# A change to a kernel

A Trainium2 kernel in Tile for eight cores. Each change is traced through the code before it is run; then its result is given, and at the end why.

## The reference

~~~python
import numpy as np
import jax
import jax.numpy as jnp
def _softmax(x, axis=-1):
    return jax.nn.softmax(x, axis=axis)
def _gelu(x):
    return jax.nn.gelu(x, approximate=True)
def _silu(x):
    return jax.nn.silu(x)
def _sigmoid(x):
    return jax.nn.sigmoid(x)
def _layernorm(x, axis=-1, eps=1e-05):
    m = jnp.mean(x, axis=axis, keepdims=True)
    v = jnp.var(x, axis=axis, keepdims=True)
    return (x - m) / jnp.sqrt(v + eps)
def _scatter_add(tgt, idx, src, axis=0):
    return tgt.at[idx].add(src)
def _segment_sum(src, seg, n):
    return jax.ops.segment_sum(src, seg, n)
kernel_name = 'mk_adaln_d1_jaxref_r4_23281b'
def setup_float32(seed: int=0):
    np.random.seed(seed)
    _w = jnp.asarray
    def _L0_attn_setup():
        import jax, jax.numpy as jnp
        import numpy as np
        B, T, C = (64, 64, 256)
        N_HEAD, HEAD_SIZE, KV_RANK = (16, 64, 128)
        BLOCK_SIZE = 64
        key = jax.random.key(0)
        ks = jax.random.split(key, 5)
        HD = N_HEAD * HEAD_SIZE
        def init(k, shape):
            fan_in = shape[0]
            bound = 1.0 / np.sqrt(fan_in)
            return jax.random.uniform(k, shape, jnp.float32, -bound, bound)
        return {'x': jax.random.normal(ks[0], (B, T, C), jnp.float32), 'w_kv_down': init(ks[1], (C, KV_RANK)), 'w_kv_up': init(ks[2], (KV_RANK, 2 * HD)), 'w_q': init(ks[3], (C, HD)), 'w_out': init(ks[4], (HD, C))}
    _L0_attn_in = _L0_attn_setup()
    def _L0_ffn_setup():
        import jax, jax.numpy as jnp
        import numpy as np
        E, K, D, F = (8, 2, 256, 1024)
        EPS = 1e-06
        B, S = (2, 256)
        key = jax.random.key(0)
        ks = jax.random.split(key, 6)
        s_in = 1.0 / np.sqrt(D)
        s_mid = 1.0 / np.sqrt(F)
        return {'x': jax.random.normal(ks[0], (B, S, D), dtype=jnp.float32), 'Wg': jax.random.normal(ks[1], (D, E), dtype=jnp.float32) * s_in, 'gamma': jnp.ones((E, D), dtype=jnp.float32), 'beta': jnp.zeros((E, D), dtype=jnp.float32), 'W1': jax.random.normal(ks[2], (E, D, F), dtype=jnp.float32) * s_in, 'b1': jnp.zeros((E, F), dtype=jnp.float32), 'W2': jax.random.normal(ks[3], (E, F, D), dtype=jnp.float32) * s_mid, 'b2': jnp.zeros((E, D), dtype=jnp.float32)}
    _L0_ffn_in = _L0_ffn_setup()
    _L0_c = _w((lambda *s: np.random.randn(*s).astype(np.float32) * 0.05)(4, 256))
    _L0_wmod = _w((lambda *s: np.random.randn(*s).astype(np.float32) * 0.05)(256, 6 * 256) * 256 ** (-0.5))
    _d = {'L0_attn_x': _L0_attn_in['x'], 'L0_attn_w_kv_down': _L0_attn_in['w_kv_down'], 'L0_attn_w_kv_up': _L0_attn_in['w_kv_up'], 'L0_attn_w_q': _L0_attn_in['w_q'], 'L0_attn_w_out': _L0_attn_in['w_out'], 'L0_ffn_Wg': _L0_ffn_in['Wg'], 'L0_ffn_gamma': _L0_ffn_in['gamma'], 'L0_ffn_beta': _L0_ffn_in['beta'], 'L0_ffn_W1': _L0_ffn_in['W1'], 'L0_ffn_b1': _L0_ffn_in['b1'], 'L0_ffn_W2': _L0_ffn_in['W2'], 'L0_ffn_b2': _L0_ffn_in['b2'], 'L0_c': _L0_c, 'L0_wmod': _L0_wmod}
    _x0 = _d['L0_attn_x']
    _d['L0_attn_x'] = jax.random.normal(jax.random.fold_in(jax.random.key(0), 1), (4, 1024, 256), dtype=_x0.dtype)
    del _x0
    return _d
def reference_float32(L0_attn_x, L0_attn_w_kv_down, L0_attn_w_kv_up, L0_attn_w_q, L0_attn_w_out, L0_ffn_Wg, L0_ffn_gamma, L0_ffn_beta, L0_ffn_W1, L0_ffn_b1, L0_ffn_W2, L0_ffn_b2, L0_c, L0_wmod):
    def _L0_attn_ref(x, w_kv_down, w_kv_up, w_q, w_out):
        import jax, jax.numpy as jnp
        import numpy as np
        B, T, C = (64, 64, 256)
        N_HEAD, HEAD_SIZE, KV_RANK = (16, 64, 128)
        BLOCK_SIZE = 64
        Bx, Tx, Cx = x.shape
        HD = N_HEAD * HEAD_SIZE
        latent_kv = x @ w_kv_down
        kv = latent_kv @ w_kv_up
        k, v = (kv[..., :HD], kv[..., HD:])
        k = k.reshape(Bx, Tx, N_HEAD, HEAD_SIZE)
        v = v.reshape(Bx, Tx, N_HEAD, HEAD_SIZE)
        q = (x @ w_q).reshape(Bx, Tx, N_HEAD, HEAD_SIZE)
        scale = HEAD_SIZE ** (-0.5)
        att = jnp.einsum('bqhd,bkhd->bhqk', q, k) * scale
        causal = jnp.tril(jnp.ones((Tx, Tx), dtype=bool))
        att = jnp.where(causal, att, -jnp.inf)
        att = jax.nn.softmax(att, axis=-1)
        y = jnp.einsum('bhqk,bkhd->bqhd', att, v)
        y = y.reshape(Bx, Tx, HD)
        return y @ w_out
    def _L0_ffn_ref(x, Wg, gamma, beta, W1, b1, W2, b2):
        import jax, jax.numpy as jnp
        import numpy as np
        E, K, D, F = (8, 2, 256, 1024)
        EPS = 1e-06
        B, S = (2, 256)
        orig_shape = x.shape
        xf = x.reshape(-1, orig_shape[-1])
        scores = xf @ Wg
        w, idx = jax.lax.top_k(scores, K)
        w = jax.nn.softmax(w, axis=-1)
        mu = jnp.mean(xf, axis=-1, keepdims=True)
        var = jnp.var(xf, axis=-1, keepdims=True)
        xhat = (xf - mu) * jax.lax.rsqrt(var + EPS)
        normed = xhat[None, :, :] * gamma[:, None, :] + beta[:, None, :]
        h = jax.nn.relu(jnp.einsum('end,edf->enf', normed, W1) + b1[:, None, :])
        out = jnp.einsum('enf,efd->end', h, W2) + b2[:, None, :] + xf[None, :, :]
        cw = jnp.sum(w[..., None] * jax.nn.one_hot(idx, E, dtype=w.dtype), axis=1)
        y = jnp.einsum('ne,end->nd', cw, out)
        return y.reshape(orig_shape)
    x = L0_attn_x
    mod = (_silu(L0_c) @ L0_wmod).reshape(L0_c.shape[0], 6, 1, -1)
    sa, ca, ga, sb, cb, gb = (mod[:, 0], mod[:, 1], mod[:, 2], mod[:, 3], mod[:, 4], mod[:, 5])
    ga = (2 * (ga >= 0) - 1) * jnp.maximum(jnp.abs(ga), 0.25)
    gb = (2 * (gb >= 0) - 1) * jnp.maximum(jnp.abs(gb), 0.25)
    h = _layernorm(x, axis=-1) * (1 + ca) + sa
    x = x + ga * _L0_attn_ref(h, L0_attn_w_kv_down, L0_attn_w_kv_up, L0_attn_w_q, L0_attn_w_out)
    h = _layernorm(x, axis=-1) * (1 + cb) + sb
    x = x + gb * _L0_ffn_ref(h, L0_ffn_Wg, L0_ffn_gamma, L0_ffn_beta, L0_ffn_W1, L0_ffn_b1, L0_ffn_W2, L0_ffn_b2)
    return x
_drawn_inputs = setup_float32
def setup_float32(seed=0):
    import zlib
    import numpy as np
    out = dict(_drawn_inputs(seed))
    spreads = {'L0_ffn_gamma': (1.0, 0.6),
     'L0_ffn_beta': (0.0, 2.0),
     'L0_ffn_b1': (0.0, 2.0),
     'L0_ffn_b2': (0.0, 2.0)}
    factors = {'L0_attn_w_kv_down': 8.0,
     'L0_attn_w_kv_up': 8.0,
     'L0_attn_w_q': 8.0,
     'L0_attn_w_out': 8.0,
     'L0_ffn_Wg': 6.883,
     'L0_ffn_W1': 8.0,
     'L0_ffn_W2': 6.395}
    for name, (base, spread) in spreads.items():
        noise = np.random.default_rng([zlib.crc32(name.encode()), seed]).standard_normal(out[name].shape)
        drawn = base * np.exp(spread * noise) if base else spread * noise
        out[name] = jnp.asarray(drawn.astype(out[name].dtype))
    for name, factor in factors.items():
        out[name] = (out[name] * factor).astype(out[name].dtype)
    return out
def setup_inputs():
    return {k: jnp.asarray(v).astype(jnp.bfloat16) for k, v in setup_float32(0).items()}
def reference(**inputs):
    out = reference_float32(**{k: v.astype(jnp.float32) for k, v in inputs.items()})
    return jax.tree.map(lambda v: v.astype(jnp.bfloat16), out)
~~~

## The kernel

This version passes the check below. Parts that the changes do not touch are left out, as marked.

~~~python
from contextlib import ExitStack
import numpy as np
import concourse.bass as bass
import concourse.tile as tile
from concourse import mybir
F32 = mybir.dt.float32
F16 = mybir.dt.float16
BF = mybir.dt.bfloat16
U32 = mybir.dt.uint32
AF = mybir.ActivationFunctionType
ALU = mybir.AluOpType
AXX = mybir.AxisListType.X
P = 128
C = 112
def input_shard_spec():
    return {
        "L0_attn_x": (("core_a", "core_b"), None, None),
        "L0_c": (("core_a", "core_b"), None),
    }
def kernel(tc, ins, outs):
    nc = tc.nc
    x = ins["L0_attn_x"]
# ... lines 23 to 28 left out
    for a in range(64):
        pat[a, 0:P] = 1.0 if a == 0 else np.where(np.arange(P) // 2 == a, 32768.0, 0.0)
        pat[a, P:2 * P] = 0.0 if a == 0 else np.where(np.arange(P) % 64 < a, -32768.0, 0.0)
    pat_d = nc.inline_tensor(pat, name="pat_d")
    flag_np = np.ones((8, P), np.float32)
# ... lines 34 to 36 left out
    with es:
        sb = es.enter_context(tc.sbuf_pool(name="const", bufs=1))
        ps = es.enter_context(tc.psum_pool(name="ps", bufs=1))
        def psS(name):
            return ps.tile([P, 512], F32, name=name, tag="S", bufs=4)
        def psT(name):
            return ps.tile([P, 512], F32, name=name, tag="T", bufs=2)
        bankY = ps.tile([P, 512], F32, name="bankY")
        bankM = ps.tile([P, 512], F32, name="bankM")
        turn = {"Y": 0, "M": 0}
        def psY(name):
            turn["Y"] ^= 1
            return bankY[:, 256 * turn["Y"]:256 * turn["Y"] + 256]
        def psM(name, dt=F32):
            turn["M"] ^= 1
            v = bankM[:, 256 * turn["M"]:256 * turn["M"] + 256]
            return v if dt == F32 else v.bitcast(dt)
        es1 = ExitStack()
        at = es1.enter_context(tc.sbuf_pool(name="attn", bufs=1))
        es2 = ExitStack()
        fr = es2.enter_context(tc.sbuf_pool(name="front", bufs=1, side="right"))
        xs_t = [fr.tile([P, 2, 256], BF, name=f"xs{i}") for i in range(4)]
        wmod = fr.tile([P, 2, 1536], BF, name="wmod")
        wq = fr.tile([P, 2, 1024], BF, name="wq")
        wup = fr.tile([P, 2048], BF, name="wup")
        wdn = fr.tile([P, 2, 128], BF, name="wdn")
        vec = sb.tile([P, P], BF, name="vec")
        idf = sb.tile([P, P], F32, name="idf")
        flag = sb.tile([P, 1], F32, name="flag")
        patt = sb.tile([P, 2 * P], F16, name="patt")
        wo = at.tile([P, 8, 256], BF, name="wo")
        wg = sb.tile([P, 2, 8], BF, name="wg")
        b2 = sb.tile([8, 256], BF, name="b2")
        xo = sb.tile([P, 4, 256], BF, name="xo")
        tri = sb.tile([P, P], F16, name="tri")
# ... lines 72 to 85 left out
        def late_loads():
            nc.sync.dma_start(out=xs_t[1][:], in_=x[0, bass.ds(par + 255, 256), :].rearrange("(k p) c -> p k c", p=P))
            nc.sync.dma_start(out=wmod[:, :, 512:1536], in_=ins["L0_wmod"][:, 512:1536].rearrange("(k p) f -> p k f", p=P))
            nc.sync.dma_start(out=wo[:], in_=ins["L0_attn_w_out"].rearrange("(k p) f -> p k f", p=P))
            for i in range(2, 4):
                nc.sync.dma_start(out=xs_t[i][:], in_=x[0, bass.ds(par + (256 * i - 1), 256), :].rearrange("(k p) c -> p k c", p=P))
            nc.sync.dma_start(
                out=xo[:],
                in_=x[0].rearrange("(i r two) c -> r i two c", two=2, r=P)[:, :, bass.ds(par, 1), :].rearrange("r i o c -> r i (o c)"),
            )
            nc.sync.dma_start(out=tri[:], in_=tri_d[:, :])
            nc.sync.dma_start(out=wg[:], in_=ins["L0_ffn_Wg"].rearrange("(k p) f -> p k f", p=P))
            nc.sync.dma_start(out=b2[:], in_=ins["L0_ffn_b2"][:, :])
        wsrc = fr.tile([P, 512], F16, name="wsrc")
        nc.vector.memset(wsrc[:], 0.0)
        idh = sb.tile([P, P], F16, name="idh")
        idb = sb.tile([P, P], BF, name="idb")
        ones = sb.tile([P, P], F16, name="ones")
# ... lines 104 to 106 left out
        mhalf = sb.tile([P, 4], F32, name="mhalf")
        nc.gpsimd.memset(mhalf[:], -0.5)
        neg = sb.tile([P, 512], BF, name="neg")
# ... lines 110 to 112 left out
        iot = sb.tile([P, 8], F32, name="iot")
        nc.gpsimd.iota(iot[:], pattern=[[1, 8]], base=0, channel_multiplier=0, allow_small_or_imprecise_dtypes=True)
        iotC = sb.tile([P, C], F16, name="iotC")
        nc.gpsimd.iota(iotC[:], pattern=[[1, C]], base=-1024, channel_multiplier=0, allow_small_or_imprecise_dtypes=True)
        Pt = at.tile([P, 4, 1024], BF, name="Pt")
        nc.gpsimd.memset(Pt[:, :, 0:64], 0.0)
        def rstd(dst, var, eps):
            nc.gpsimd.tensor_scalar(out=dst, in0=var, scalar1=eps, scalar2=None, op0=ALU.add)
            nc.gpsimd.tensor_tensor(out=dst, in0=dst, in1=mhalf[:, 0:dst.shape[-1]], op=ALU.pow)
# ... lines 122 to 128 left out
        vT = sb.tile([P, 98], F32, name="vT")
        nc.vector.tensor_copy(vT[:], pv[:, 0:98])
        sc = sb.tile([P, 2], F32, name="sc")
# ... lines 132 to 134 left out
        scb = sb.tile([P, 2], F16, name="scb")
# ... lines 136 to 140 left out
        modc = sb.tile([P, 4], F32, name="modc")
        nc.vector.tensor_copy(modc[:, 0:2], pm[:, 0:2])
        nc.vector.tensor_scalar(out=modc[:, 2:4], in0=pm[:, 2:4], scalar1=1.0, scalar2=None, op0=ALU.add)
        modr = sb.tile([P, 4, 256], F32, name="modr")
        ga, sbm, cbm, gb = (modr[:, j, :] for j in range(4))
        wog = at.tile([P, 8, 256], F16, name="wog")
        b2g = sb.tile([8, 256], F16, name="b2g")
        scr = sb.tile([P, 2, P], F16, name="scr")
        def mod_row(j):
            def f():
                s0 = (512, 768, 1024, 1280)[j]
                if j == 0:
                    for k in range(2):
                        nc.gpsimd.tensor_copy(scr[:, k, :], scb[:, k:k + 1].to_broadcast([P, P]))
                pr = psM("pr")
                for k in range(2):
                    nc.tensor.matmul(pr[:], scr[:, k, :], wmod[:, k, s0:s0 + 256], start=(k == 0), stop=(k == 1))
                if j in (0, 3):
                    sg = at.tile([P, 256], F32, name="sg")
                    nc.vector.tensor_scalar(out=sg[:], in0=pr[:], scalar1=0.0, scalar2=2.0, op0=ALU.is_ge, op1=ALU.mult)
                    nc.scalar.activation(modr[:, j, :], pr[:], AF.Abs)
                    nc.gpsimd.tensor_scalar(out=modr[:, j, :], in0=modr[:, j, :], scalar1=0.25, scalar2=None, op0=ALU.max)
                    nc.vector.scalar_tensor_tensor(out=modr[:, j, :], in0=sg[:], scalar=-1.0, in1=modr[:, j, :], op0=ALU.add, op1=ALU.mult)
                elif j == 2:
                    nc.vector.tensor_scalar(out=modr[:, j, :], in0=pr[:], scalar1=1.0, scalar2=None, op0=ALU.add)
                else:
                    nc.scalar.copy(modr[:, j, :], pr[:])
                if j == 0:
                    for k in range(8):
                        nc.gpsimd.tensor_tensor(out=wog[:, k, :], in0=wo[:, k, :], in1=ga, op=ALU.mult)
                if j == 3:
                    nc.gpsimd.tensor_tensor(out=b2g[:], in0=b2[:], in1=modr[0:8, 3, :], op=ALU.mult)
            return f
        KP = at.tile([P, 8, 1024], F16, name="KP")
        ka = at.tile([P, 16, 1024], F16, name="ka")
        V = at.tile([P, 8, 16, 65], F16, name="V")
        nc.gpsimd.memset(V[:, 1:8, :, 64:65], 1.0)
        qab = [at.tile([P, 8, P], F16, name=f"qa{n}") for n in range(3)]
        for n in range(3):
            nc.vector.tensor_copy(qab[n][64:128, :, :], patt[64:128, P:2 * P].unsqueeze(1).to_broadcast([64, 8, P]))
        QPs, qas, ysbs = {}, {}, {}
        def front(i):
            xs = xs_t[i]
            xn = fr.tile([P, 2, 256], F16, name="xn", bufs=2)
            hT = fr.tile([P, 2, 256], F16, name="hT", bufs=2)
            lat = fr.tile([P, 256], F16, name="lat", bufs=2)
            QP = at.tile([P, 8, P], F16, name="QP", bufs=2)
            QPs[i] = QP
            for hf in range(2):
                qas[i, hf] = qab[(2 * i + hf) % 3]
            def f0():
                st = fr.tile([P, 2, 6], F32, name="st", bufs=2)
                mv = fr.tile([P, 2, 2], F32, name="mv", bufs=2)
                rs = fr.tile([P, 2], F32, name="rs", bufs=2)
                for k in range(2):
                    nc.vector.bn_stats(st[:, k, :], xs[:, k, :])
                    nc.vector.bn_aggr(mv[:, k, :], st[:, k, :])
                rstd(rs[:], mv[:, :, 1], 1e-5)
                for k in range(2):
                    nc.vector.tensor_scalar(out=xn[:, k, :], in0=xs[:, k, :], scalar1=mv[:, k, 0:1], scalar2=rs[:, k:k + 1],
                                            op0=ALU.subtract, op1=ALU.mult)
                for k in range(2):
                    o = 256 * i + 128 * k
                    (nc.vector if i == 0 else nc.gpsimd).tensor_copy(
                        ka[64:128, :, o:o + 128], patt[64:128, 0:P].unsqueeze(1).to_broadcast([64, 16, P]))
            def f1():
                pt = psM("pt", F16)
                for c in range(2):
                    for k in range(2):
                        nc.tensor.transpose(pt[:, 256 * c + 128 * k:256 * c + 128 * k + 128], xn[:, k, 128 * c:128 * c + 128], idh[:])
                nc.vector.tensor_scalar(out=hT[:, 0, :], in0=pt[:, 0:256], scalar1=modc[:, 2:3], scalar2=modc[:, 0:1], op0=ALU.mult, op1=ALU.add)
                nc.scalar.activation(hT[:, 1, :], pt[:, 256:512], AF.Identity, bias=modc[:, 1:2], scale=modc[:, 3:4])
            def f2():
                pl = psM("pl")
                for c in range(2):
                    nc.tensor.matmul(pl[:], wdn[:, c, :], hT[:, c, :], start=(c == 0), stop=(c == 1))
                nc.scalar.copy(lat[:], pl[:])
            def fq(g):
                def f():
                    hTo = [hT[:, c, :].rearrange("p (n two) -> p n two", two=2)[:, :, 1] for c in range(2)]
                    pq = psS("pq")
                    for hq in range(4):
                        hp = 4 * g + hq
                        for c in range(2):
                            nc.tensor.matmul(pq[:, 128 * hq:128 * hq + 128], wq[:, c, 128 * hp:128 * hp + 128], hTo[c], start=(c == 0), stop=(c == 1))
                    nc.scalar.mul(QP[:, 4 * g:4 * g + 4, :].rearrange("p h q -> p (h q)"), pq[:], 0.125)
                return f
            def qdma(hf):
                def f():
                    for s in range(2):
                        nc.sync.dma_start(out=qas[i, hf][0:64, s::2, :], in_=QP[64 * s:64 * s + 64, 4 * hf:4 * hf + 4, :])
                return f
            def fk(g):
                def f():
                    pk = psS("pk")
                    for hq in range(2):
                        hp = 2 * g + hq
                        nc.tensor.matmul(pk[:, 256 * hq:256 * hq + 256], wup[:, 128 * hp:128 * hp + 128], lat[:], start=True, stop=True)
                    nc.scalar.copy(KP[:, 2 * g:2 * g + 2, 256 * i:256 * i + 256], pk[:].rearrange("p (h t) -> p h t", h=2))
                    if g % 2 == 1:
                        for s in range(2):
                            nc.sync.dma_start(out=ka[0:64, 4 * (g - 1) + s:4 * g + 4:2, 256 * i:256 * i + 256],
                                              in_=KP[64 * s:64 * s + 64, 2 * g - 2:2 * g + 2, 256 * i:256 * i + 256])
                return f
            def fv(k, n):
                def f():
                    kb = 2 * i + k
                    pvv = psS("pvv")
                    nc.tensor.matmul(pvv[:], lat[:, 128 * k:128 * k + 128], wup[:, 1024 + 512 * n:1536 + 512 * n], start=True, stop=True)
                    src = pvv[:].rearrange("p (h d) -> p h d", d=64)
                    if kb == 0:
                        nc.scalar.activation(V[:, kb, 8 * n:8 * n + 8, 0:64], src, AF.Copy, scale=flag[:, 0:1])
                        if n == 0:
                            nc.vector.tensor_scalar(out=V[:, 0, :, 64], in0=ones[:, 0:16], scalar1=flag[:, 0:1], scalar2=None, op0=ALU.mult)
                    else:
                        nc.scalar.copy(V[:, kb, 8 * n:8 * n + 8, 0:64], src)
                return f
            return [f0, f1, f2, fk(0), fk(1), fq(0), fk(2), fk(3), fq(1), qdma(0)], [qdma(1)] + [fv(k, n) for n in range(2) for k in range(2)]
        def maxp(i, hf):
            n = 256 * (i + 1)
            st = {}
            def pair(j):
                def f():
                    QP = QPs[i]
                    if j == 0:
                        st["mg"] = at.tile([P, 8], F32, name="mg", bufs=2)
                        st["ma"] = at.tile([P, 8], F32, name="ma", bufs=2)
                    mg, ma = st["mg"], st["ma"]
                    hp = 4 * hf + j
                    banks = [(0, n)] if n <= 512 else [(0, n - 512), (n - 512, 512)]
                    for bi, (n0, w) in enumerate(banks):
                        sm = [psS("sm0"), psS("sm1")]
                        for s in range(2):
                            nc.tensor.matmul(sm[s][:, 0:w], QP[64 * s:64 * s + 64, hp, :],
                                             KP[64 * s:64 * s + 64, hp, n0:n0 + w], start=True, stop=True)
                        for s in range(2):
                            h = 2 * j + s
                            if bi + 1 < len(banks):
                                nc.vector.tensor_reduce(out=ma[:, h:h + 1], in_=sm[s][:, 0:w], axis=AXX, op=ALU.max)
                            else:
                                jk = at.tile([P, 512], BF, name="jk", bufs=1)
                                nc.vector.tensor_tensor_reduce(out=jk[:, 0:w], in0=sm[s][:, 0:w], in1=neg[:, 512 - w:512], scale=1.0,
                                                               scalar=(-3e38 if len(banks) == 1 else ma[:, h:h + 1]),
                                                               op0=ALU.add, op1=ALU.max, accum_out=mg[:, h:h + 1])
                return f
            def fin():
                pmt = psM("pmt")
                nc.tensor.transpose(pmt[0:8, 0:128], st["mg"][:], idf[:])
                mt = at.tile([8, P], F16, name="mt", bufs=2)
                nc.vector.tensor_scalar(out=mt[:], in0=pmt[0:8, 0:128], scalar1=-1.0, scalar2=None, op0=ALU.mult)
                nc.sync.dma_start(out=qas[i, hf][64:65, :, :].rearrange("o h t -> o (h t)"), in_=mt[:])
            return [pair(j) for j in range(4)] + [fin]
        slot = [0]
        pend = []
        def attn_steps(i, hf):
            if hf == 0:
                ysbs[i] = at.tile([P, 1024], F16, name="ysb", bufs=2)
# ... lines 298 to 300 left out
            def step(hx):
                def f():
                    qa = qas[i, hf]
                    segs = [(2 * i + 1, 64)] + [(kb, 128) for kb in range(2 * i + 1)]
                    banks = [segs[0:4], segs[4:]] if i > 1 else [segs]
                    s0 = slot[0]
                    slot[0] = (slot[0] + per) % 4
                    off = 64
                    for bank in banks:
                        sT = psT("sT")
                        col = 0
                        for u in range(per):
                            hl = hx + u
                            h = 8 * hf + hl
                            for kb, w in bank:
                                kk = slice(128 * kb, 128 * kb + 128)
                                if kb == 2 * i + 1:
                                    nc.tensor.matmul(sT[:, col:col + 64], ka[:, h, kk], qa[:, hl, 64:128], start=True, stop=True)
                                elif kb == 2 * i:
                                    nc.tensor.matmul(sT[:, col:col + 64], ka[:, h, kk], qa[:, hl, 0:64], start=True, stop=True)
                                    nc.tensor.matmul(sT[:, col + 64:col + 128], ka[0:65, h, kk], qa[0:65, hl, 64:128], start=True, stop=True)
                                else:
                                    nc.tensor.matmul(sT[:, col:col + 128], ka[0:65, h, kk], qa[0:65, hl, :], start=True, stop=True)
                                col += w
                        wid = col // per
                        if per == 1:
                            nc.scalar.activation(Pt[:, s0, off:off + wid], sT[:, 0:wid], AF.Exp)
                        else:
                            nc.scalar.activation(Pt[:, s0:s0 + per, off:off + wid], sT[:, 0:col].rearrange("p (u w) -> p u w", u=per), AF.Exp)
                        off += wid
                    def pvmm():
                        for u in range(per):
                            hl = hx + u
                            h = 8 * hf + hl
                            g = hl // 3
                            g0, gn = 3 * g, min(3, 8 - 3 * g)
                            if hl == g0:
                                yps[g] = psY("yp")
                            yp = yps[g]
                            c0 = 65 * (hl - g0)
                            for n, kb in enumerate([2 * i + 1] + list(range(2 * i + 1))):
                                nc.tensor.matmul(yp[:, c0:c0 + 65], Pt[:, s0 + u, 128 * n:128 * n + 128], V[:, kb, h, :],
                                                 start=(n == 0), stop=(n == 2 * i + 1))
                            if hl == g0 + gn - 1:
                                yv = yp[:, 0:65 * gn].rearrange("p (h d) -> p h d", d=65)
                                rl = at.tile([P, 3], F32, name="rl", bufs=3)
                                nc.vector.reciprocal(rl[:, 0:gn], yv[:, :, 64])
                                h0 = 512 * hf + 64 * g0
                                nc.vector.tensor_tensor(out=ysb[:, h0:h0 + 64 * gn].rearrange("p (h d) -> p h d", d=64), in0=yv[:, :, 0:64],
                                                        in1=rl[:, 0:gn].unsqueeze(2).to_broadcast([P, gn, 64]), op=ALU.mult)
                    while pend:
                        pend.pop(0)()
                    pend.append(pvmm)
                return f
            return [step(hx) for hx in range(0, 8, per)]
        def flush():
            while pend:
                pend.pop(0)()
        rr = sb.tile([P, 4, 256], F32, name="rr")
        xh = sb.tile([P, 4, 256], F16, name="xh")
        csum = sb.tile([P, 8], F32, name="csum")
        cwh = sb.tile([P, 4, 8], F16, name="cwh")
        selh = sb.tile([P, 4, 8], F16, name="selh")
        posm = sb.tile([P, 4, 8], F32, name="posm")
        cwT = sb.tile([8, 4, P], F16, name="cwT")
        mine = sb.tile([P, 4, 256], BF, name="mine")
        def wg_colsum():
            pg = psM("pgs")
            for c in range(2):
                nc.tensor.matmul(pg[:, 0:8], ones[:], wg[:, c, :], start=(c == 0), stop=(c == 1))
            nc.vector.tensor_copy(csum[:], pg[:, 0:8])
        def post(i):
            st_ = {}
            def p0():
                yT = sb.tile([P, 8, P], F16, name="yT", bufs=1)
                st_["yT"] = yT
                for g in range(2):
                    pyt = psM("pyt", F16)
                    for c in range(4):
                        nc.tensor.transpose(pyt[:, 128 * c:128 * c + 128], ysbs[i][:, 512 * g + 128 * c:512 * g + 128 * c + 128], idh[:])
                    nc.scalar.copy(yT[:, 4 * g:4 * g + 4, :].rearrange("p c q -> p (c q)"), pyt[:])
            def p1():
                po = psM("po")
                yT = st_["yT"]
                for c in range(8):
                    nc.tensor.matmul(po[:], yT[:, c, :], wog[:, c, :], start=(c == 0), stop=(c == 7))
                x2 = sb.tile([P, 256], F32, name="x2", bufs=2)
                xf = sb.tile([P, 256], F32, name="xf", bufs=2)
                nc.vector.tensor_tensor(out=x2[:], in0=po[:], in1=xo[:, i, :], op=ALU.add)
                st = sb.tile([P, 6], F32, name="st2", bufs=2)
                mv = sb.tile([P, 2], F32, name="mv2", bufs=2)
                mv3 = sb.tile([P, 2], F32, name="mv3", bufs=2)
                rs = sb.tile([P, 1], F32, name="rs2", bufs=2)
                rs3 = sb.tile([P, 1], F32, name="rs3", bufs=2)
                sd3 = sb.tile([P, 1], F32, name="sd3", bufs=2)
                nc.vector.bn_stats(st[:], x2[:])
                nc.vector.bn_aggr(mv[:], st[:])
                rstd(rs[:], mv[:, 1:2], 1e-5)
                nc.vector.scalar_tensor_tensor(out=xf[:], in0=x2[:], scalar=mv[:, 0:1], in1=cbm, op0=ALU.subtract, op1=ALU.mult)
                nc.vector.scalar_tensor_tensor(out=xf[:], in0=xf[:], scalar=rs[:, 0:1], in1=sbm, op0=ALU.mult, op1=ALU.add)
                st3 = sb.tile([P, 6], F32, name="st3", bufs=2)
                nc.vector.bn_stats(st3[:], xf[:])
                nc.vector.bn_aggr(mv3[:], st3[:])
                rstd(rs3[:], mv3[:, 1:2], 1e-6)
                nc.vector.tensor_scalar(out=xh[:, i, :], in0=xf[:], scalar1=mv3[:, 0:1], scalar2=rs3[:, 0:1], op0=ALU.subtract, op1=ALU.mult)
                nc.vector.reciprocal(sd3[:], rs3[:])
                nc.gpsimd.tensor_tensor(out=rr[:, i, :], in0=xf[:], in1=gb, op=ALU.mult)
                nc.gpsimd.tensor_tensor(out=rr[:, i, :], in0=rr[:, i, :], in1=x2[:], op=ALU.add)
                st_["mv3"], st_["sd3"] = mv3, sd3
            def p2():
                mv3, sd3 = st_["mv3"], st_["sd3"]
                pxt = psM("pxt", F16)
                for c in range(2):
                    nc.tensor.transpose(pxt[:, 128 * c:128 * c + 128], xh[:, i, 128 * c:128 * c + 128], idh[:])
                xhT = sb.tile([P, 256], F16, name="xhT", bufs=2)
                nc.scalar.copy(xhT[:], pxt[:, 0:256])
                st_["xhT"] = xhT
            def p3():
# ... lines 419 to 422 left out
                tmp8 = sb.tile([P, 8], F32, name="tmp8", bufs=2)
                scr8 = sb.tile([P, 8], F32, name="scr8", bufs=2)
                top = sb.tile([P, 8], F32, name="top", bufs=2)
                tix = sb.tile([P, 8], U32, name="tix", bufs=2)
                tixf = sb.tile([P, 2], F32, name="tixf", bufs=2)
                dw = sb.tile([P, 1], F32, name="dw", bufs=2)
                w12 = sb.tile([P, 2], F32, name="w12", bufs=2)
                oh = sb.tile([P, 2, 8], F32, name="oh", bufs=2)
# ... lines 431 to 454 left out
        def load_w(pool, e):
            w1 = pool.tile([P, 2, 1024], BF, name=f"w1_{e}")
            w2 = pool.tile([P, 8, 256], BF, name=f"w2_{e}")
            ws[e] = (w1, w2)
            return [lambda: nc.sync.dma_start(out=w1[:], in_=ins["L0_ffn_W1"][e].rearrange("(k p) f -> p k f", p=P)),
                    lambda: nc.sync.dma_start(out=w2[:], in_=ins["L0_ffn_W2"][e].rearrange("(k p) f -> p k f", p=P))]
        def dispatch(b):
            pool = sb if b == 0 else fp[0]
            Sel = sb.tile([P, 2, 8, C], F16, name="Sel", bufs=1)
            nT = pool.tile([P, 8, 2, C], F16, name="nT")
            SelT = pool.tile([C, 8, 2, P], F16, name="SelT")
            cws = sb.tile([C, 8], F32, name="cws", bufs=2)
            Sels[b], ns[b], SelTs[b], cwss[b] = Sel, nT, SelT, cws
            def dsel(eg):
                def f():
                    for t in range(2):
                        for e in range(4 * eg, 4 * eg + 4):
                            nc.vector.tensor_scalar(out=Sel[:, t, e, :], in0=iotC[:], scalar1=posm[:, 2 * b + t, e:e + 1], scalar2=None, op0=ALU.is_equal)
                return f
            def dg(eg, c):
                def f():
                    pgt = psT("pgt")
                    for t in range(2):
                        nc.tensor.matmul(pgt[:, 0:4 * C], xh[:, 2 * b + t, 128 * c:128 * c + 128],
                                         Sel[:, t, 4 * eg:4 * eg + 4, :].rearrange("p e j -> p (e j)"), start=(t == 0), stop=(t == 1))
                    for q in range(4):
                        e = 4 * eg + q
                        gcol, bcol = vT[:, 2 + 2 * e + c:3 + 2 * e + c], vT[:, 18 + 2 * e + c:19 + 2 * e + c]
                        if q % 2:
                            nc.scalar.activation(nT[:, e, c, :], pgt[:, C * q:C * q + C], AF.Identity, bias=bcol, scale=gcol)
                        else:
                            nc.vector.tensor_scalar(out=nT[:, e, c, :], in0=pgt[:, C * q:C * q + C], scalar1=gcol, scalar2=bcol, op0=ALU.mult, op1=ALU.add)
                return f
            def dt(eq):
                def f():
                    pst = psM("pst", F16)
                    for q in range(2):
                        for t in range(2):
                            nc.tensor.transpose(pst[0:C, 256 * q + 128 * t:256 * q + 128 * t + 128], Sel[:, t, 2 * eq + q, :], idh[:])
                    dst = SelT[:, 2 * eq:2 * eq + 2, :, :].rearrange("p e t q -> p (e t q)")
                    if eq % 2:
                        nc.scalar.copy(dst, pst[0:C, :])
                    else:
                        nc.vector.tensor_copy(dst, pst[0:C, :])
                return f
            def dw():
                pcw = psM("pcw")
                for e in range(8):
                    for t in range(2):
                        nc.tensor.matmul(pcw[0:C, e:e + 1], Sel[:, t, e, :], cwh[:, 2 * b + t, e:e + 1], start=(t == 0), stop=(t == 1))
                nc.vector.tensor_copy(cws[:], pcw[0:C, 0:8])
                pct = psM("pct", F16)
                for t in range(2):
                    nc.tensor.transpose(pct[0:8, 128 * t:128 * t + 128], cwh[:, 2 * b + t, :], idh[:])
                nc.vector.tensor_copy(cwT[:, 2 * b:2 * b + 2, :].rearrange("p t q -> p (t q)"), pct[0:8, 0:256])
            return [dsel(0), dg(0, 0), dg(0, 1), dsel(1), dg(1, 0), dg(1, 1), dw, dt(0), dt(1), dt(2), dt(3)]
        def ffn(b):
            nT, SelT, cws = ns[b], SelTs[b], cwss[b]
            ysl = sb.tile([C, 8, 256], F16, name="ysl", bufs=1)
            hids = {}
            def l1(e):
                def f():
                    w1, w2 = ws[e]
                    hid = sb.tile([P, 8, C], F16, name="hid", bufs=2)
                    hids[e] = hid
                    for g in range(2):
                        ph = psS("ph")
                        for q in range(4):
                            fi = 4 * g + q
                            for c in range(2):
                                nc.tensor.matmul(ph[:, C * q:C * q + C], w1[:, c, 128 * fi:128 * fi + 128], nT[:, e, c, :], start=(c == 0), stop=(c == 1))
                        for q in range(4):
                            fi = 4 * g + q
                            bcol = vT[:, 34 + 8 * e + fi:35 + 8 * e + fi]
                            if q % 2 == 0:
                                nc.scalar.activation(hid[:, fi, :], ph[:, C * q:C * q + C], AF.Relu, bias=bcol)
                            else:
                                nc.vector.tensor_scalar(out=hid[:, fi, :], in0=ph[:, C * q:C * q + C], scalar1=bcol, scalar2=0.0, op0=ALU.add, op1=ALU.max)
                return f
            def l2(e):
                def f():
                    w1, w2 = ws[e]
                    pa = psM("pa")
                    for fi in range(8):
                        nc.tensor.matmul(pa[0:C, :], hids[e][:, fi, :], w2[:, fi, :], start=(fi == 0), stop=(fi == 7))
                    nc.vector.scalar_tensor_tensor(out=ysl[:, e, :], in0=pa[0:C, :], scalar=cws[:, e:e + 1], in1=modr[0:C, 3, :], op0=ALU.mult, op1=ALU.mult)
                return f
            def comb(t):
                def f():
                    i = 2 * b + t
                    pc = psM("pc")
                    nc.tensor.matmul(pc[:], cwT[:, i, :], b2g[:, :], start=True, stop=False)
                    for e in range(8):
                        nc.tensor.matmul(pc[:], SelT[:, e, t, :], ysl[:, e, :], start=False, stop=(e == 7))
                    nc.vector.tensor_tensor(out=mine[:, i, :], in0=pc[:], in1=rr[:, i, :], op=ALU.add)
                return f
            return [l1(0)] + [g for e in range(8) for g in ([l1(e + 1)] if e < 7 else []) + [l2(e)]], [comb(0), comb(1)]
        def run(fg, bg):
            done = 0
            for n, f in enumerate(fg):
                f()
                want = (len(bg) * (n + 1) + len(fg) - 1) // len(fg)
                while done < want:
                    bg[done]()
                    done += 1
        def mix(a, b):
            out_, ia, ib = [], 0, 0
            while ia < len(a) or ib < len(b):
                if ib >= len(b) or (ia < len(a) and ia * len(b) <= ib * len(a)):
                    out_.append(a[ia])
                    ia += 1
                else:
                    out_.append(b[ib])
                    ib += 1
            return out_
        wl = [f for e in range(4) for f in load_w(sb, e)]
        fa, fv0 = front(0)
        for f in fa:
            f()
        late_loads()
        for f in maxp(0, 0) + fv0:
            f()
        fa, fv1 = front(1)
        run(attn_steps(0, 0), mix(maxp(0, 1), fa))
        run(attn_steps(0, 1), mix(maxp(1, 0), fv1 + [mod_row(j) for j in range(4)]))
        fa, fv2 = front(2)
        run(attn_steps(1, 0), mix(maxp(1, 1), fa + [wg_colsum] + wl[0:1]))
        run(attn_steps(1, 1), mix(maxp(2, 0), fv2 + post(0) + wl[1:3]))
        fa, fv3 = front(3)
        run(attn_steps(2, 0), mix(maxp(2, 1), fa + wl[3:5]))
        run(attn_steps(2, 1), mix(maxp(3, 0), fv3 + post(1) + wl[5:8]))
        es2.close()
        w45 = es.enter_context(tc.sbuf_pool(name="w45", bufs=1, side="right", reuse_waits="tile"))
        wl2 = load_w(w45, 4) + load_w(w45, 5)
        run(attn_steps(3, 0), mix(maxp(3, 1), dispatch(0) + wl2))
        f0, c0 = ffn(0)
        run(attn_steps(3, 1), mix(f0[0:8], post(2)))
        flush()
        f0 = f0[8:]
        run(f0[0:3], post(3))
        es1.close()
        fp[0] = es.enter_context(tc.sbuf_pool(name="ffn", bufs=1, reuse_waits="tile"))
        for f in load_w(fp[0], 6) + load_w(fp[0], 7):
            f()
        d1 = dispatch(1)
        run(f0[3:], d1)
        for f in c0:
            f()
        f1, c1 = ffn(1)
# ... lines 604 to 606 left out
        for b in range(2):
            every = gp.tile([P, 8, 512], BF, name=f"every{b}")
# ... lines 609 to 617 left out
~~~

## The check

Each version is built for the chip and then run in the instruction-level simulator with its race detector on. The run must end, and the outputs must be finite and agree with the reference within bounds. A version can fail by a data race, a semaphore race, a deadlock, NaN or inf, wrong values, a read of memory that it has not written, or a refusal by the build. The simulator fills memory that was never written with NaN and refuses most reads of bytes that still belong to an earlier tile. Tile gives a tile its slot at its first write; tiles of one tag take their slots in the order in which the code first writes them, while other ready work may be reordered; a deadlock over slots is found when the kernel is built.

## Change 1, to the kernel above

~~~diff
--- before.py
+++ after.py
@@ -38,19 +38,13 @@
         sb = es.enter_context(tc.sbuf_pool(name="const", bufs=1))
         ps = es.enter_context(tc.psum_pool(name="ps", bufs=1))
         def psS(name):
-            return ps.tile([P, 512], F32, name=name, tag="S", bufs=4)
+            return ps.tile([P, 512], F32, name=name, tag="S", bufs=3)
         def psT(name):
             return ps.tile([P, 512], F32, name=name, tag="T", bufs=2)
-        bankY = ps.tile([P, 512], F32, name="bankY")
-        bankM = ps.tile([P, 512], F32, name="bankM")
-        turn = {"Y": 0, "M": 0}
-        def psY(name):
-            turn["Y"] ^= 1
-            return bankY[:, 256 * turn["Y"]:256 * turn["Y"] + 256]
+        def psY(name, dt=F32):
+            return ps.tile([P, 512] if dt == F32 else [P, 1024], dt, name=name, tag="Y", bufs=2)
         def psM(name, dt=F32):
-            turn["M"] ^= 1
-            v = bankM[:, 256 * turn["M"]:256 * turn["M"] + 256]
-            return v if dt == F32 else v.bitcast(dt)
+            return ps.tile([P, 512] if dt == F32 else [P, 1024], dt, name=name, tag="M", bufs=1)
         es1 = ExitStack()
         at = es1.enter_context(tc.sbuf_pool(name="attn", bufs=1))
         es2 = ExitStack()
@@ -154,17 +148,17 @@
                         nc.gpsimd.tensor_copy(scr[:, k, :], scb[:, k:k + 1].to_broadcast([P, P]))
                 pr = psM("pr")
                 for k in range(2):
-                    nc.tensor.matmul(pr[:], scr[:, k, :], wmod[:, k, s0:s0 + 256], start=(k == 0), stop=(k == 1))
+                    nc.tensor.matmul(pr[:, 0:256], scr[:, k, :], wmod[:, k, s0:s0 + 256], start=(k == 0), stop=(k == 1))
                 if j in (0, 3):
                     sg = at.tile([P, 256], F32, name="sg")
-                    nc.vector.tensor_scalar(out=sg[:], in0=pr[:], scalar1=0.0, scalar2=2.0, op0=ALU.is_ge, op1=ALU.mult)
-                    nc.scalar.activation(modr[:, j, :], pr[:], AF.Abs)
+                    nc.vector.tensor_scalar(out=sg[:], in0=pr[:, 0:256], scalar1=0.0, scalar2=2.0, op0=ALU.is_ge, op1=ALU.mult)
+                    nc.scalar.activation(modr[:, j, :], pr[:, 0:256], AF.Abs)
                     nc.gpsimd.tensor_scalar(out=modr[:, j, :], in0=modr[:, j, :], scalar1=0.25, scalar2=None, op0=ALU.max)
                     nc.vector.scalar_tensor_tensor(out=modr[:, j, :], in0=sg[:], scalar=-1.0, in1=modr[:, j, :], op0=ALU.add, op1=ALU.mult)
                 elif j == 2:
-                    nc.vector.tensor_scalar(out=modr[:, j, :], in0=pr[:], scalar1=1.0, scalar2=None, op0=ALU.add)
+                    nc.vector.tensor_scalar(out=modr[:, j, :], in0=pr[:, 0:256], scalar1=1.0, scalar2=None, op0=ALU.add)
                 else:
-                    nc.scalar.copy(modr[:, j, :], pr[:])
+                    nc.scalar.copy(modr[:, j, :], pr[:, 0:256])
                 if j == 0:
                     for k in range(8):
                         nc.gpsimd.tensor_tensor(out=wog[:, k, :], in0=wo[:, k, :], in1=ga, op=ALU.mult)
@@ -175,8 +169,8 @@
         ka = at.tile([P, 16, 1024], F16, name="ka")
         V = at.tile([P, 8, 16, 65], F16, name="V")
         nc.gpsimd.memset(V[:, 1:8, :, 64:65], 1.0)
-        qab = [at.tile([P, 8, P], F16, name=f"qa{n}") for n in range(3)]
-        for n in range(3):
+        qab = [at.tile([P, 8, P], F16, name=f"qa{n}") for n in range(4)]
+        for n in range(4):
             nc.vector.tensor_copy(qab[n][64:128, :, :], patt[64:128, P:2 * P].unsqueeze(1).to_broadcast([64, 8, P]))
         QPs, qas, ysbs = {}, {}, {}
         def front(i):
@@ -187,7 +181,7 @@
             QP = at.tile([P, 8, P], F16, name="QP", bufs=2)
             QPs[i] = QP
             for hf in range(2):
-                qas[i, hf] = qab[(2 * i + hf) % 3]
+                qas[i, hf] = qab[(2 * i + hf) % 4]
             def f0():
                 st = fr.tile([P, 2, 6], F32, name="st", bufs=2)
                 mv = fr.tile([P, 2, 2], F32, name="mv", bufs=2)
@@ -197,7 +191,7 @@
                     nc.vector.bn_aggr(mv[:, k, :], st[:, k, :])
                 rstd(rs[:], mv[:, :, 1], 1e-5)
                 for k in range(2):
-                    nc.vector.tensor_scalar(out=xn[:, k, :], in0=xs[:, k, :], scalar1=mv[:, k, 0:1], scalar2=rs[:, k:k + 1],
+                    (nc.vector if i == 0 else nc.gpsimd).tensor_scalar(out=xn[:, k, :], in0=xs[:, k, :], scalar1=mv[:, k, 0:1], scalar2=rs[:, k:k + 1],
                                             op0=ALU.subtract, op1=ALU.mult)
                 for k in range(2):
                     o = 256 * i + 128 * k
@@ -213,8 +207,8 @@
             def f2():
                 pl = psM("pl")
                 for c in range(2):
-                    nc.tensor.matmul(pl[:], wdn[:, c, :], hT[:, c, :], start=(c == 0), stop=(c == 1))
-                nc.scalar.copy(lat[:], pl[:])
+                    nc.tensor.matmul(pl[:, 0:256], wdn[:, c, :], hT[:, c, :], start=(c == 0), stop=(c == 1))
+                nc.scalar.copy(lat[:], pl[:, 0:256])
             def fq(g):
                 def f():
                     hTo = [hT[:, c, :].rearrange("p (n two) -> p n two", two=2)[:, :, 1] for c in range(2)]
@@ -255,7 +249,7 @@
                     else:
                         nc.scalar.copy(V[:, kb, 8 * n:8 * n + 8, 0:64], src)
                 return f
-            return [f0, f1, f2, fk(0), fk(1), fq(0), fk(2), fk(3), fq(1), qdma(0)], [qdma(1)] + [fv(k, n) for n in range(2) for k in range(2)]
+            return [f0, f1, f2, fk(0), fk(1), fq(0), fk(2), fk(3), fq(1)], [qdma(0), qdma(1)] + [fv(k, n) for n in range(2) for k in range(2)]
         def maxp(i, hf):
             n = 256 * (i + 1)
             st = {}
@@ -263,8 +257,8 @@
                 def f():
                     QP = QPs[i]
                     if j == 0:
-                        st["mg"] = at.tile([P, 8], F32, name="mg", bufs=2)
-                        st["ma"] = at.tile([P, 8], F32, name="ma", bufs=2)
+                        st["mg"] = at.tile([P, 8], F32, name="mg", bufs=3)
+                        st["ma"] = at.tile([P, 8], F32, name="ma", bufs=3)
                     mg, ma = st["mg"], st["ma"]
                     hp = 4 * hf + j
                     banks = [(0, n)] if n <= 512 else [(0, n - 512), (n - 512, 512)]
@@ -374,19 +368,18 @@
             def p0():
                 yT = sb.tile([P, 8, P], F16, name="yT", bufs=1)
                 st_["yT"] = yT
-                for g in range(2):
-                    pyt = psM("pyt", F16)
-                    for c in range(4):
-                        nc.tensor.transpose(pyt[:, 128 * c:128 * c + 128], ysbs[i][:, 512 * g + 128 * c:512 * g + 128 * c + 128], idh[:])
-                    nc.scalar.copy(yT[:, 4 * g:4 * g + 4, :].rearrange("p c q -> p (c q)"), pyt[:])
+                pyt = psM("pyt", F16)
+                for c in range(8):
+                    nc.tensor.transpose(pyt[:, 128 * c:128 * c + 128], ysbs[i][:, 128 * c:128 * c + 128], idh[:])
+                nc.vector.tensor_copy(yT[:].rearrange("p c q -> p (c q)"), pyt[:])
             def p1():
                 po = psM("po")
                 yT = st_["yT"]
                 for c in range(8):
-                    nc.tensor.matmul(po[:], yT[:, c, :], wog[:, c, :], start=(c == 0), stop=(c == 7))
+                    nc.tensor.matmul(po[:, 0:256], yT[:, c, :], wog[:, c, :], start=(c == 0), stop=(c == 7))
                 x2 = sb.tile([P, 256], F32, name="x2", bufs=2)
                 xf = sb.tile([P, 256], F32, name="xf", bufs=2)
-                nc.vector.tensor_tensor(out=x2[:], in0=po[:], in1=xo[:, i, :], op=ALU.add)
+                nc.vector.tensor_tensor(out=x2[:], in0=po[:, 0:256], in1=xo[:, i, :], op=ALU.add)
                 st = sb.tile([P, 6], F32, name="st2", bufs=2)
                 mv = sb.tile([P, 2], F32, name="mv2", bufs=2)
                 mv3 = sb.tile([P, 2], F32, name="mv3", bufs=2)
@@ -396,8 +389,9 @@
                 nc.vector.bn_stats(st[:], x2[:])
                 nc.vector.bn_aggr(mv[:], st[:])
                 rstd(rs[:], mv[:, 1:2], 1e-5)
-                nc.vector.scalar_tensor_tensor(out=xf[:], in0=x2[:], scalar=mv[:, 0:1], in1=cbm, op0=ALU.subtract, op1=ALU.mult)
-                nc.vector.scalar_tensor_tensor(out=xf[:], in0=xf[:], scalar=rs[:, 0:1], in1=sbm, op0=ALU.mult, op1=ALU.add)
+                nc.gpsimd.tensor_scalar(out=xf[:], in0=x2[:], scalar1=mv[:, 0:1], scalar2=rs[:, 0:1], op0=ALU.subtract, op1=ALU.mult)
+                nc.gpsimd.tensor_tensor(out=xf[:], in0=xf[:], in1=cbm, op=ALU.mult)
+                nc.gpsimd.tensor_tensor(out=xf[:], in0=xf[:], in1=sbm, op=ALU.add)
                 st3 = sb.tile([P, 6], F32, name="st3", bufs=2)
                 nc.vector.bn_stats(st3[:], xf[:])
                 nc.vector.bn_aggr(mv3[:], st3[:])
@@ -469,7 +463,7 @@
                 def f():
                     for t in range(2):
                         for e in range(4 * eg, 4 * eg + 4):
-                            nc.vector.tensor_scalar(out=Sel[:, t, e, :], in0=iotC[:], scalar1=posm[:, 2 * b + t, e:e + 1], scalar2=None, op0=ALU.is_equal)
+                            (nc.vector if t == 0 else nc.gpsimd).tensor_scalar(out=Sel[:, t, e, :], in0=iotC[:], scalar1=posm[:, 2 * b + t, e:e + 1], scalar2=None, op0=ALU.is_equal)
                 return f
             def dg(eg, c):
                 def f():
@@ -487,11 +481,11 @@
                 return f
             def dt(eq):
                 def f():
-                    pst = psM("pst", F16)
-                    for q in range(2):
+                    pst = psY("pst", F16)
+                    for q in range(4):
                         for t in range(2):
-                            nc.tensor.transpose(pst[0:C, 256 * q + 128 * t:256 * q + 128 * t + 128], Sel[:, t, 2 * eq + q, :], idh[:])
-                    dst = SelT[:, 2 * eq:2 * eq + 2, :, :].rearrange("p e t q -> p (e t q)")
+                            nc.tensor.transpose(pst[0:C, 256 * q + 128 * t:256 * q + 128 * t + 128], Sel[:, t, 4 * eq + q, :], idh[:])
+                    dst = SelT[:, 4 * eq:4 * eq + 4, :, :].rearrange("p e t q -> p (e t q)")
                     if eq % 2:
                         nc.scalar.copy(dst, pst[0:C, :])
                     else:
@@ -507,7 +501,7 @@
                 for t in range(2):
                     nc.tensor.transpose(pct[0:8, 128 * t:128 * t + 128], cwh[:, 2 * b + t, :], idh[:])
                 nc.vector.tensor_copy(cwT[:, 2 * b:2 * b + 2, :].rearrange("p t q -> p (t q)"), pct[0:8, 0:256])
-            return [dsel(0), dg(0, 0), dg(0, 1), dsel(1), dg(1, 0), dg(1, 1), dw, dt(0), dt(1), dt(2), dt(3)]
+            return [dsel(0), dg(0, 0), dg(0, 1), dsel(1), dg(1, 0), dg(1, 1), dw, dt(0), dt(1)]
         def ffn(b):
             nT, SelT, cws = ns[b], SelTs[b], cwss[b]
             ysl = sb.tile([C, 8, 256], F16, name="ysl", bufs=1)
@@ -534,19 +528,19 @@
             def l2(e):
                 def f():
                     w1, w2 = ws[e]
-                    pa = psM("pa")
+                    pa = psY("pa")
                     for fi in range(8):
-                        nc.tensor.matmul(pa[0:C, :], hids[e][:, fi, :], w2[:, fi, :], start=(fi == 0), stop=(fi == 7))
-                    nc.vector.scalar_tensor_tensor(out=ysl[:, e, :], in0=pa[0:C, :], scalar=cws[:, e:e + 1], in1=modr[0:C, 3, :], op0=ALU.mult, op1=ALU.mult)
+                        nc.tensor.matmul(pa[0:C, 0:256], hids[e][:, fi, :], w2[:, fi, :], start=(fi == 0), stop=(fi == 7))
+                    nc.vector.scalar_tensor_tensor(out=ysl[:, e, :], in0=pa[0:C, 0:256], scalar=cws[:, e:e + 1], in1=modr[0:C, 3, :], op0=ALU.mult, op1=ALU.mult)
                 return f
             def comb(t):
                 def f():
                     i = 2 * b + t
-                    pc = psM("pc")
-                    nc.tensor.matmul(pc[:], cwT[:, i, :], b2g[:, :], start=True, stop=False)
+                    pc = psY("pc")
+                    nc.tensor.matmul(pc[:, 0:256], cwT[:, i, :], b2g[:, :], start=True, stop=False)
                     for e in range(8):
-                        nc.tensor.matmul(pc[:], SelT[:, e, t, :], ysl[:, e, :], start=False, stop=(e == 7))
-                    nc.vector.tensor_tensor(out=mine[:, i, :], in0=pc[:], in1=rr[:, i, :], op=ALU.add)
+                        nc.tensor.matmul(pc[:, 0:256], SelT[:, e, t, :], ysl[:, e, :], start=False, stop=(e == 7))
+                    nc.vector.tensor_tensor(out=mine[:, i, :], in0=pc[:, 0:256], in1=rr[:, i, :], op=ALU.add)
                 return f
             return [l1(0)] + [g for e in range(8) for g in ([l1(e + 1)] if e < 7 else []) + [l2(e)]], [comb(0), comb(1)]
         def run(fg, bg):
@@ -568,25 +562,34 @@
                     ib += 1
             return out_
         wl = [f for e in range(4) for f in load_w(sb, e)]
-        fa, fv0 = front(0)
-        for f in fa:
+        mx = {(i, hf): maxp(i, hf) for i in range(4) for hf in range(2)}
+        halves = [(i, hf) for i in range(4) for hf in range(2)]
+        def ahead(u):
+            r = []
+            if u + 1 < 8:
+                r += mx[halves[u + 1]][2:]
+            if u + 2 < 8:
+                r += mx[halves[u + 2]][0:2]
+            return r
+        fa0, fv0 = front(0)
+        for f in fa0:
             f()
         late_loads()
-        for f in maxp(0, 0) + fv0:
+        fa1, fv1 = front(1)
+        for f in mx[0, 0] + fv0 + mx[0, 1][0:2] + fa1:
             f()
-        fa, fv1 = front(1)
-        run(attn_steps(0, 0), mix(maxp(0, 1), fa))
-        run(attn_steps(0, 1), mix(maxp(1, 0), fv1 + [mod_row(j) for j in range(4)]))
-        fa, fv2 = front(2)
-        run(attn_steps(1, 0), mix(maxp(1, 1), fa + [wg_colsum] + wl[0:1]))
-        run(attn_steps(1, 1), mix(maxp(2, 0), fv2 + post(0) + wl[1:3]))
-        fa, fv3 = front(3)
-        run(attn_steps(2, 0), mix(maxp(2, 1), fa + wl[3:5]))
-        run(attn_steps(2, 1), mix(maxp(3, 0), fv3 + post(1) + wl[5:8]))
+        run(attn_steps(0, 0), mix(ahead(0), fv1))
+        fa2, fv2 = front(2)
+        run(attn_steps(0, 1), mix(ahead(1), [mod_row(j) for j in range(4)] + fa2))
+        run(attn_steps(1, 0), mix(ahead(2), fv2 + [wg_colsum] + wl[0:2]))
+        fa3, fv3 = front(3)
+        run(attn_steps(1, 1), mix(ahead(3), post(0) + fa3 + wl[2:4]))
+        run(attn_steps(2, 0), mix(ahead(4), fv3 + wl[4:6]))
+        run(attn_steps(2, 1), mix(ahead(5), post(1) + wl[6:8]))
         es2.close()
         w45 = es.enter_context(tc.sbuf_pool(name="w45", bufs=1, side="right", reuse_waits="tile"))
         wl2 = load_w(w45, 4) + load_w(w45, 5)
-        run(attn_steps(3, 0), mix(maxp(3, 1), dispatch(0) + wl2))
+        run(attn_steps(3, 0), mix(ahead(6), dispatch(0) + wl2))
         f0, c0 = ffn(0)
         run(attn_steps(3, 1), mix(f0[0:8], post(2)))
         flush()
~~~

### Trace

1. Hunks in the diff's order:
   - PSUM: tag S goes from 4 to 3 banks. The halves of `bankY`/`bankM` become tags Y (bufs=2) and M (bufs=1), with whole-bank tiles.
   - `mod_row`, `f2`, `p1`: PSUM views narrowed to `0:256`.
   - `qab`: four buffers, index modulo 4.
   - `f0`: `xn` on gpsimd for i > 0.
   - `qdma(0)` moves to the second list of `front`.
   - `mg`/`ma`: bufs=3.
   - `p0`: eight transposes in one bank, copied by vector.
   - `p1`: `xf` as three gpsimd operations.
   - `dsel`: t=1 on gpsimd.
   - `dt`: four experts per `psY` bank, two steps.
   - `l2`, `comb`: `psY`.
   - Driver: `ahead(u)` runs the maxima further ahead; fronts, loads and posts move.

2. PSUM space. S 3 + T 2 + Y 2 + M 1 = 8 banks. An F32 tile is 512*4 = 2048 bytes and an F16 tile 1024*2 = 2048 bytes, one bank each. The Trainium skill gives eight 2 KiB banks per partition, so the total fits exactly.

3. Can S with three slots block? `pair` holds `sm0` and `sm1`, two tiles; both are reduced before the next bank's pair is first written. `fq`, `fk`, `fv` and `l1` hold one at a time. Two live tiles fit in three slots.

4. Does any step hold two M tiles, now that there is one slot? `f1` (`pt`), `f2` (`pl`), `fin` (`pmt`), `p0`, `p1`, `p2`, `wg_colsum` and `mod_row` each take one and read it out themselves. `dw` takes `pcw`, copies it into `cws`, then first writes `pct`. `pv` is copied into `vT` before the printed reads of `pm`. The body of `p3` and the setup lines are partly left out; nothing printed holds two.

5. Can Y lock up? A `yp` group stays open across steps: with three heads per group its first matmul comes in one `pvmm` and its last in a later one. Take attn(3,1): `yp` holds one slot, and background `l2(0)` writes `pa` in the other. The `scalar_tensor_tensor` into `ysl` reads `pa` out, needing nothing from the open `yp`. `l2(1)` then takes a freed slot, since Tile draws slots from a free pool. When the next `yp` opens, the previous one has been read by `reciprocal` and `tensor_tensor`. At most one long-lived tile plus one transient exist. `dt(0)` and `dt(1)` in attn(3,0) behave alike, and `comb` runs after the flush. No cycle.

6. Do accumulation flags disturb neighbours? In one `yp` bank, head hl's chain over kb finishes before the next head's `start`. The Trainium skill's PSUM page says `first_mm` clears bits over the whole bank and quadrants, not data; finished heads keep their values. `pa`, `pc` and `yp` no longer share a bank. The eight transposes in `pyt` never accumulate; each block is 128 contiguous F16 values, 256 bytes, aligned. Holds.

7. Shapes. `dt(eq)`: 256*3+128+128 = 1024 columns at the last trip; `SelT[:, 4*eq:4*eq+4]` has 4*2*128 = 1024. eq=0 and 1 cover experts 0..7. `p0`: 8*128 = 1024 on both sides. These agree.

8. Are the maxima run before their operands? Before attn(0,0): `mx[0,0]`, `fv0`, `mx[0,1][0:2]`, `fa1`. `ahead(0)` gives `mx[0,1][2:]` and `mx[1,0][0:2]`, with QP and KP of 1 from `fa1`. `ahead(2)` starts `mx[2,0]` in attn(1,0); `fa2` ran in attn(0,1). `ahead(4)` starts `mx[3,0]` in attn(2,0); `fa3` ran in attn(1,1). `ahead(6)` finishes `mx[3,1]` in attn(3,0), ahead of attn(3,1). Each `fin` precedes its half.

9. Does `qdma(0)` come too late or overwrite live queries? It is first in fv: `fv0` before attn(0,0), `fv1` in attn(0,0), `fv2` in attn(1,0), `fv3` in attn(2,0), always before attn(i,0). Buffers: i=0 uses 0,1; i=1 uses 2,3; i=2 uses 0,1; i=3 uses 2,3. `fv2` overwrites 0,1 after attn(0,*) score steps were written; `fv3` overwrites 2,3 after attn(1,*). Earliest is `fin` of (2,0) in attn(1,1), row 64 of buffer 0, free by then. The mask rows come from `for n in range(4)`, so `qa3` is filled as well.

10. Rotating SBUF tags. QP(2) is written in attn(0,1); QP(0)'s last reader is `mx[0,1][2:]` in attn(0,0). QP(3) is written in attn(1,1), after QP(1)'s readers in attn(1,0). lat(2) follows `fv0`; lat(3) follows `fv1`. `mg`: at most two or three live among three slots. ysb(2) is first written in attn(2,0), after `post(0)` in attn(1,1) read ysb(0); ysb(3) follows `post(1)`. No wait points forward.

11. Other orders. `mod_row` builds `wog`, `cbm`, `sbm` and `b2g` in attn(0,1), and `wg_colsum` runs in attn(1,0); both precede `post(0)`. V blocks 2,3 come from `fv1` in attn(0,0). All front readers end in attn(2,0) before `es2.close()`. The eight `wl` pieces load before `ffn(0)`.

12. New gpsimd operands: `xs`, `xn`, `mv`, `rs`, `xf`, `x2`, `cbm`, `sbm`, `iotC`, `posm`, `Sel` are all SBUF, which the ban on GpSimd in PSUM allows. Algebra: ((x2-m)*rs)*cbm+sbm equals the old ((x2-m)*cbm)*rs+sbm. Semaphores are Tile's.

13. Space, in bytes per partition with small tiles padded to 32. attn: 4096+8192+4096+1024+16384+32768+16640+8192+4096+192+1024+512+4096+96 = 101408. Front about 25344. const about 81344 with four experts, dispatch and ffn tiles. Sum 208096 against about 212,800 (about 208 KiB). Growth is 2112. About 4.7 KB remains for unprinted tiles, which cannot be counted; the printed ones fit.

14. Weighing. No printed line yields a race, a stale read or wrong algebra. The riskiest new access is `pa = psY("pa")` beside an open `yp`, closed by `pa` being read out in the same `l2` with a second slot free. Residual doubt lies in a second M tile inside unprinted `p3` and in the narrow SBUF margin. The forecast is a pass.

Verdict before the run: it passes the check (chance of passing: 77 in 100).

### Result

The version passed the check.

## Why change 1 passed

A near version produced NaN or inf:

~~~text
concourse.bass_interp.WorkerFailure: Worker process crashed during simulation: 1 (exit code 1), 2 (exit code 1), 3 (exit code 1), 4 (exit code 1), 5 (exit code 1), 6 (exit code 1), 7 (exit code 1), 8 (exit code 1)
Worker 1 raised bass_rust.NonfiniteError: dt.float32@sT_1241_set:[[512, 128], [1, 448]]_acted has 17 nonfinite elements, 0.02964564732142857%
(The other workers' errors are in this exception's `raised`, and on stderr.)
~~~

From that version to this one:

~~~diff
--- before.py
+++ after.py
@@ -250,5 +250,5 @@
                         nc.scalar.copy(V[:, kb, 8 * n:8 * n + 8, 0:64], src)
                 return f
-            return [f0, f1, f2, fk(0), fk(1), fq(0), fk(2), fk(3), fq(1), qdma(0), qdma(1)], [fv(k, n) for n in range(2) for k in range(2)]
+            return [f0, f1, f2, fk(0), fk(1), fq(0), fk(2), fk(3), fq(1)], [qdma(0), qdma(1)] + [fv(k, n) for n in range(2) for k in range(2)]
         def maxp(i, hf):
             n = 256 * (i + 1)
@@ -579,9 +579,9 @@
         for f in mx[0, 0] + fv0 + mx[0, 1][0:2] + fa1:
             f()
+        run(attn_steps(0, 0), mix(ahead(0), fv1))
         fa2, fv2 = front(2)
-        run(attn_steps(0, 0), mix(ahead(0), fv1))
         run(attn_steps(0, 1), mix(ahead(1), [mod_row(j) for j in range(4)] + fa2))
+        run(attn_steps(1, 0), mix(ahead(2), fv2 + [wg_colsum] + wl[0:2]))
         fa3, fv3 = front(3)
-        run(attn_steps(1, 0), mix(ahead(2), fv2 + [wg_colsum] + wl[0:2]))
         run(attn_steps(1, 1), mix(ahead(3), post(0) + fa3 + wl[2:4]))
         run(attn_steps(2, 0), mix(ahead(4), fv3 + wl[4:6]))
~~~

The place most easily broken is the reuse of the four `qab` buffers: chunk 3 takes the indices of chunk 1, since `qas[i, hf] = qab[(2 * i + hf) % 4]` gives 2 and 3 to both. The passing version puts `[qdma(0), qdma(1)]` at the head of the second list of `front`. So `fv3` writes them inside attn(2,0), after every score step of attn(1,1) is in the code; `fv2` does the same in attn(1,0), after attn(0,*).

In the near version both copies ended the first list. `fa3` runs inside attn(1,1), whose steps still read `qas[1, 1]`, which is `qab[3]`. Chunk 3's queries then reach rows 0 to 63 while row 64 still holds chunk 1's negated maximum, so `AF.Exp` no longer gets a bounded argument. Tile orders accesses by the code's order, so no race is reported, only wrong operands.

The message fits: an `sT` tile of 448 columns, and attn(1,*) has 64+3*128 = 448; 17 of 57344 elements is 0.0296%. The first banks of i=2 and 3 are also 448 wide, but nothing overwrites their queries before their steps in either version; a tile of i=0 is a multiple of 192 wide, and attn(1,0) ends before `fa3`. That leaves attn(1,1); since `post`'s list is left out, how many of its steps follow the write cannot be counted. Moving the `front` calls only renames objects, since tiles get slots at first write. The rule comes from the code's order.

On a chip. No chip run of this version is shown, and a pass in the simulator leaves that open.

The trace in hindsight. The forecast was right. Step 9 decided it: it names the reused buffers and shows that `qdma` for chunk 3 runs in attn(2,0), after attn(1,*). One phrase there is off: "Earliest is `fin` of (2,0) in attn(1,1)". The first write into a reused buffer is `qdma(0)` from `fv2` in attn(1,0), still after attn(0,*); `fin` is the earliest only for row 64. Step 6 is off where it says that `pa`, `pc` and `yp` "no longer share a bank": before the change `yp` was in `bankY` and the other two in `bankM`, and now all three take the two banks of tag Y in turn, one live tile to a bank. The space sums recount: 101408 + 25344 + 81344 = 208096, leaving about 4,700 bytes. The pass settles the open doubts on unprinted tiles and on a second `psM` tile in `p3` for the build and simulator. Steps 4 and 13 rested on left-out lines.

To carry over. When a change runs loads further ahead into buffers shared by index modulo, check each write against the last step in code order that reads the earlier owner, including steps in the same interleaved run.
